# A change to a kernel

A Trainium2 kernel in Tile for eight cores. Each change is traced through the code before it is run; then its result is given, and at the end why.

## The inputs

From the reference program:

~~~python
kernel_name = 'mk_adj_ffn_d1_adj_r2_57984c'
~~~

The reference program's inputs, by name, type and shape, before any split over the cores:

~~~text
x: bfloat16 [4096, 128]
adj: bfloat16 [4096, 4096]
L0_gnn_kernel: bfloat16 [128, 128]
L0_gnn_bias: bfloat16 [128]
L0_gnn_beta: bfloat16 [4096]
L0_ffn_Wr: bfloat16 [128, 64]
L0_ffn_br: bfloat16 [64]
L0_ffn_W1: bfloat16 [64, 128, 256]
L0_ffn_b1: bfloat16 [64, 256]
L0_ffn_W2: bfloat16 [64, 256, 128]
L0_ffn_b2: bfloat16 [64, 128]
~~~

## The kernel

This version passes the check below.

~~~python
from concourse import mybir, bass
from concourse.libnrt import PhysicalAddress, get_dma_mask_from_physical, logical_to_physical_core_id
from concourse.masks import make_identity, make_upper_triangular
A = mybir.AluOpType
F = mybir.ActivationFunctionType
bf = mybir.dt.bfloat16
i32 = mybir.dt.int32
f32 = mybir.dt.float32
u32 = mybir.dt.uint32
C = 16
YW = 130
def input_shard_spec():
    rows = ("core_a", "core_b", "hbm")
    return {"x": (rows, None), "adj": (rows, None), "L0_gnn_beta": (rows,)}
def kernel(tc, ins, outs):
    nc = tc.nc
    out = outs[0]
    groups = [list(range(8))]
    with (
        tc.sbuf_pool(name="const", bufs=1) as cst,
        tc.sbuf_pool(name="work", bufs=1) as sb,
        tc.psum_pool(name="ps", bufs=1) as ps,
    ):
        gk = cst.tile([128, 128], bf, name="gk")
        x_lin = sb.tile([128, 4, 128], bf, name="x_lin")
        x_own = sb.tile([128, 4, 128], bf, name="x_own")
        adj = [sb.tile([128, 4096], bf, name=f"adj{t}") for t in range(2)]
        av = ins["adj"][0:256, :].rearrange("(p t) j -> p t j", t=2)
        def load_adj(q, t, h):
            q.dma_start(out=adj[t][:, h * 2048:(h + 1) * 2048], in_=av[:, t, h * 2048:(h + 1) * 2048])
        nc.scalar.dma_start(out=gk[:], in_=ins["L0_gnn_kernel"][:, :])
        nc.sync.dma_start(out=x_lin[:], in_=ins["x"].rearrange("(b p) f -> p b f", p=128))
        nc.scalar.preload_act_table_set("natural_log_exp_and_others")
        load_adj(nc.sync, 0, 0)
        nc.sync.dma_start(out=x_own[:].rearrange("p (h t) f -> p h t f", t=2), in_=ins["x"].rearrange("(h p t) f -> p h t f", h=2, t=2))
        beta_bf = cst.tile([128, 4], bf, name="beta_bf")
        nc.sync.dma_start(out=beta_bf[:].rearrange("p (h t) -> p h t", t=2), in_=ins["L0_gnn_beta"].rearrange("(h p t) -> p h t", h=2, t=2))
        wr_bf = cst.tile([128, 64], bf, name="wr_bf")
        nc.sync.dma_start(out=wr_bf[:], in_=ins["L0_ffn_Wr"][:, :])
        load_adj(nc.sync, 0, 1)
        nc.sync.dma_start(out=adj[1][:, 0:512], in_=av[:, 1, 0:512])
        gb = cst.tile([128, 128], bf, name="gb")
        def small_loads():
            nc.vector.memset(gb[0:1, 0:1], 0.0)
            nc.sync.dma_start(out=gb[:], in_=ins["L0_gnn_bias"][:].unsqueeze(0).to_broadcast([128, 128]))
            nc.sync.dma_start(out=br_bf[:], in_=ins["L0_ffn_br"][:].unsqueeze(0).to_broadcast([128, 64]))
            nc.sync.dma_start(out=b1r[:], in_=ins["L0_ffn_b1"][own8, :])
            nc.sync.dma_start(out=b2r[:], in_=ins["L0_ffn_b2"][own8, :])
        br_bf = cst.tile([128, 64], bf, name="br_bf")
        b1r = cst.tile([8, 256], bf, name="b1r")
        b2r = cst.tile([8, 128], bf, name="b2r")
        w1 = cst.tile([128, 8, 256], bf, name="w1")
        w2 = cst.tile([128, 8, 2, 128], bf, name="w2")
        sp_pid = nc.sync.partition_id()
        own8 = bass.ds(sp_pid * 8, 8)
        def load_w1():
            nc.sync.dma_start(out=w1[:], in_=ins["L0_ffn_W1"][own8, :, :].rearrange("e d h -> d e h"))
        def load_w2():
            nc.gpsimd.memset(w2[0:1, 0, 0, 0:1], 0.0)
            nc.sync.dma_start(out=w2[:], in_=ins["L0_ffn_W2"][own8, :, :].rearrange("e (p k) f -> p e k f", k=2))
        tailb = ps.tile([128, 4, 128], f32, name="tailb")
        turn = [0]
        own_tail = []
        def tail(w=128, b=0):
            if b == 2:
                if not own_tail:
                    own_tail.append(ps.tile([128, 4, 128], f32, name="pt", bufs=3))
                t = own_tail[0]
            else:
                t = tailb
            turn[0] += 1
            return t[:, turn[0] % 4, 0:w]
        def bank():
            return ps.tile([128, 512], f32, name="acc", bufs=2)
        warm = cst.tile([128, 128], bf, name="warm")
        idb = cst.tile([128, 128], bf, name="idb")
        eps = cst.tile([128, 1], f32, name="eps")
        cen = cst.tile([128, 128], bf, name="cen")
        idf = cst.tile([128, 128], f32, name="idf")
        tri = cst.tile([128, 128], bf, name="tri")
        iota_e = cst.tile([128, 64], f32, name="iota_e")
        iota_e1 = cst.tile([1, 64], f32, name="iota_e1")
        iota_c = cst.tile([128, 8, C, 8], bf, name="iota_c")
        ysend = sb.tile([128, 4, YW], bf, name="ysend")
        yself = sb.tile([128, 4, YW], bf, name="yself")
        def spin(n):
            idle = bank()
            for i in range(n):
                nc.tensor.matmul(idle[:, 0:128], lhsT=warm[:], rhs=warm[:], start=True, stop=True)
        def constants():
            nc.vector.memset(warm[:], 0.0)
            make_identity(nc, idb[:])
            nc.vector.memset(eps[:], 1e-5)
            nc.vector.memset(one[:], 1.0)
            nc.vector.memset(ysend[:, :, 128:YW], 1.0)
            for h in range(2):
                nc.gpsimd.memset(ev[h][:], 0.0)
            nc.vector.memset(yself[:, :, 128:YW], 1.0)
            spin(16)
            nc.vector.tensor_scalar(cen[:], idb[:], -1.0 / 128, None, op0=A.add)
        def more_constants():
            nc.gpsimd.tensor_copy(idf[:], idb[:])
            make_upper_triangular(nc, tri[:])
            nc.gpsimd.iota(iota_c[:], [[0, 8], [1, C], [0, 8]], base=1, channel_multiplier=0, allow_small_or_imprecise_dtypes=True)
            nc.gpsimd.iota(iota_e1[:], [[1, 64]], base=1, channel_multiplier=0, allow_small_or_imprecise_dtypes=True)
            nc.gpsimd.iota(iota_e[:], [[1, 64]], base=0, channel_multiplier=0, allow_small_or_imprecise_dtypes=True)
        def rstd_of(out_ap, var_ap):
            nc.scalar.activation(out_ap, var_ap, F.Ln, bias=eps[:, 0:1])
            nc.scalar.activation(out_ap, out_ap, F.Exp, scale=-0.5)
        yall = sb.tile([128, 8, 4 * YW], bf, name="yall")
        mk = lambda n: [sb.tile([128, 8, 2, C, 8], bf, name=f"{n}{h}") for h in range(2)]
        rx, sx, ry, sy = mk("rx"), mk("sx"), mk("ry"), mk("sy")
        ob = [sb.tile([128, 2, 128], bf, name=f"ob{h}") for h in range(2)]
        ev = [sb.tile([128, 8, 256], bf, name=f"ev{h}") for h in range(2)]
        flat = lambda t: t[:].rearrange("p r t c e -> p r (t c e)")
        xb = sb.tile([128, 4, 128], f32, name="xb")
        mv = sb.tile([128, 12, 2], f32, name="mv")
        rs = sb.tile([128, 12], f32, name="rs")
        kh = cst.tile([128, 128], bf, name="kh")
        kl = cst.tile([128, 128], bf, name="kl")
        wrc = cst.tile([128, 64], f32, name="wrc")
        xT = sb.tile([128, 512], bf, name="xT")
        def times_k(dst, cols, scale):
            pks = [ps.tile([128, 2, 128], f32, name="mm", bufs=2) for _ in range(2)]
            for b in range(4):
                pk = pks[b // 2][:, b % 2, :]
                nc.tensor.matmul(pk, lhsT=cols(b), rhs=kh[:], start=True, stop=False)
                nc.tensor.matmul(pk, lhsT=cols(b), rhs=kl[:], start=False, stop=True)
            for b in range(4):
                pk = pks[b // 2][:, b % 2, :]
                if b >= 2:
                    nc.scalar.activation(dst[:, b, 0:128], pk, F.Copy, scale=scale[:, b:b + 1])
                else:
                    nc.vector.tensor_scalar(dst[:, b, 0:128], pk, scale[:, b:b + 1], None, op0=A.mult)
        def four_stats(src, k):
            st = sb.tile([128, 4, 6], f32, name="st4", bufs=2)
            for b in range(4):
                nc.vector.bn_stats(st[:, b, :], src[:, b, :])
            for b in range(4):
                nc.vector.bn_aggr(mv[:, k + b, :], st[:, b, :])
        def own():
            pxT = ps.tile([128, 4, 128], bf, name="pt", bufs=3)
            pkc = tail()
            for b in range(4):
                nc.tensor.transpose(pxT[:, b, :], x_lin[:, b, :], idb[:])
            nc.tensor.matmul(pkc, lhsT=cen[:], rhs=gk[:], start=True, stop=True)
            nc.scalar.copy(xT[:], pxT[:].rearrange("p b q -> p (b q)"))
            st = sb.tile([128, 4, 6], f32, name="st4", bufs=2)
            for b in range(3):
                nc.vector.bn_stats(st[:, b, :], x_lin[:, b, :])
            nc.vector.tensor_copy(kh[:], pkc)
            nc.vector.bn_stats(st[:, 3, :], x_lin[:, 3, :])
            nc.vector.tensor_tensor(kl[:], pkc, kh[:], op=A.subtract)
            for b in range(4):
                nc.vector.bn_aggr(mv[:, b, :], st[:, b, :])
            rstd_of(rs[:, 0:4], mv[:, 0:4, 1])
            times_k(ysend, lambda b: xT[:, b * 128:(b + 1) * 128], rs[:, 0:4])
        def own_self():
            four_stats(x_own, 8)
            rstd_of(rs[:, 8:12], mv[:, 8:12, 1])
            times_k(yself, lambda b: xT[:].rearrange("f (h p t) -> f h t p", h=2, t=2)[:, b // 2, b % 2, :], rs[:, 8:12])
        beta = cst.tile([128, 4], f32, name="beta")
        br = cst.tile([128, 64], f32, name="br")
        dbeta = cst.tile([128, 4, 128], bf, name="dbeta")
        def own_rest():
            pw = tail(64)
            nc.tensor.matmul(pw, lhsT=cen[:], rhs=wr_bf[:], start=True, stop=True)
            nc.vector.tensor_copy(beta[:], beta_bf[:])
            for b in range(4):
                nc.vector.tensor_scalar(dbeta[:, b, :], idb[:], beta[:, b:b + 1], None, op0=A.mult)
            nc.vector.tensor_copy(wrc[:], pw)
            for b in range(4):
                nc.vector.tensor_tensor(xb[:, b, :], x_own[:, b, :], gb[:], op=A.add)
            nc.vector.tensor_copy(br[:], br_bf[:])
        aT = [sb.tile([128, 32, 128], bf, name=f"aT{t}") for t in range(2)]
        aT1 = sb.tile([128, 32, 256], bf, name="aTh")
        def T(b, g, dve):
            pt = ps.tile([128, 8, 128], bf, name="pt", bufs=3)
            for k in range(8):
                n = g * 8 + k
                nc.tensor.transpose(pt[:, k, :], adj[b][:, n * 128:(n + 1) * 128], idb[:])
            if dve:
                nc.vector.tensor_copy(aT[b][:, g * 8:(g + 1) * 8, :], pt[:])
            else:
                nc.scalar.copy(aT[b][:, g * 8:(g + 1) * 8, :], pt[:])
        def transposed_load(g):
            nc.sync.dma_start_transpose(aT1[:, g * 8:(g + 1) * 8, :], ins["adj"][256:512, g * 1024:(g + 1) * 1024])
        x1 = sb.tile([128, 4, 128], f32, name="x1")
        zb = sb.tile([128, 4, 128], bf, name="zb")
        sc = sb.tile([128, 4], f32, name="sc")
        ms = sb.tile([128, 4], f32, name="ms")
        S = [sb.tile([128, 8, C, 8], bf, name=f"S{b}") for b in range(4)]
        SG = [sb.tile([128, 8, C, 8], bf, name=f"SG{b}") for b in range(4)]
        m8 = sb.tile([128, 4, 8], f32, name="m8")
        lg = sb.tile([128, 4, 64], f32, name="lg")
        oh = sb.tile([128, 4, 2, 64], bf, name="oh")
        gt = sb.tile([128, 4, 64], bf, name="gt")
        gt2 = sb.tile([128, 4, 2, 64], bf, name="gt2")
        g = sb.tile([128, 3, 4], f32, name="g")
        gg = sb.tile([128, 4, 2], f32, name="gg")
        i8 = sb.tile([128, 4, 8], u32, name="i8")
        idx = sb.tile([128, 4, 2], f32, name="idx")
        one = cst.tile([128, 1], f32, name="one")
        sel = sb.tile([128, 4, 64], bf, name="sel")
        posm = sb.tile([128, 4, 64], bf, name="posm")
        accs = {}
        def Q(b, q):
            if q == 0:
                accs[b] = bank()
            pa = accs[b][:, 0:129]
            for n in range(q * 8, q * 8 + 8):
                r, c = divmod(n, 4)
                w = aT[b][:, n, :] if b < 2 else aT1[:, n, :].rearrange("p (q t) -> p t q", t=2)[:, b - 2, :]
                nc.tensor.matmul(pa, lhsT=w, rhs=yall[:, r, c * YW:c * YW + 129], start=(n == 0), stop=False)
            if q == 3:
                nc.tensor.matmul(pa, lhsT=dbeta[:, b, :], rhs=yself[:, b, 0:129], start=False, stop=True)
        def s0a(b):
            pa = accs.pop(b)
            nc.vector.reciprocal(sc[:, b:b + 1], pa[:, 128:129])
            nc.vector.scalar_tensor_tensor(x1[:, b, :], pa[:, 0:128], sc[:, b:b + 1], xb[:, b, :], op0=A.mult, op1=A.add)
        sts = {}
        def s0b(b):
            sts[b] = sb.tile([128, 6], f32, name="st", bufs=4)
            nc.vector.bn_stats(sts[b][:], x1[:, b, :])
        def s0c(b):
            nc.vector.bn_aggr(mv[:, 4 + b, :], sts.pop(b)[:])
        def s0(b):
            s0a(b), s0b(b), s0c(b)
        def over_slots(ap):
            return ap.rearrange("p (r e) -> p r e", r=8).unsqueeze(2).to_broadcast([128, 8, C, 8])
        pls = {}
        def s1a(b):
            pz = tail(128, b)
            nc.tensor.transpose(pz, x1[:, b, :], idf[:])
            pls[b] = sb.tile([128, 128], f32, name="xT1", bufs=2)
            nc.scalar.copy(pls[b][:], pz)
        def s1b(b):
            k = 4 + b
            rstd_of(rs[:, k:k + 1], mv[:, k, 1:2])
        def zs(b):
            k = 4 + b
            nc.gpsimd.tensor_scalar(zb[:, b, :], x1[:, b, :], mv[:, k, 0:1], rs[:, k:k + 1], op0=A.subtract, op1=A.mult)
        def zshift(b):
            k = 4 + b
            nc.gpsimd.tensor_scalar(ms[:, b:b + 1], mv[:, k, 0:1], rs[:, k:k + 1], -1.0, op0=A.mult, op1=A.mult)
        def zs_act(b):
            k = 4 + b
            nc.scalar.activation(zb[:, b, :], x1[:, b, :], F.Identity, bias=ms[:, b:b + 1], scale=rs[:, k:k + 1])
        def s1(b):
            s1a(b), s1b(b), zs(b)
        def s2a(b):
            pl = tail(64, b)
            nc.tensor.matmul(pl, lhsT=pls.pop(b)[:], rhs=wrc[:], start=True, stop=True)
            pls[b] = pl
        def s2b(b):
            k = 4 + b
            nc.vector.scalar_tensor_tensor(lg[:, b, :], pls.pop(b), rs[:, k:k + 1], br[:], op0=A.mult, op1=A.add)
        def s2c(b):
            nc.vector.max(m8[:, b, :], lg[:, b, :])
        def s2d(b):
            nc.vector.tensor_scalar(sel[:, b, :], lg[:, b, :], m8[:, b, 1:2], None, op0=A.is_ge)
        def s2(b):
            s2a(b), s2b(b), s2c(b), s2d(b)
        def s3a(b):
            pr = tail(64, b)
            nc.tensor.matmul(pr, lhsT=tri[:], rhs=sel[:, b, :], start=True, stop=True)
            pls[b] = pr
        def s3b(b):
            nc.vector.tensor_tensor(posm[:, b, :], pls.pop(b), sel[:, b, :], op=A.mult)
        def s3c(b, rr=slice(0, 8)):
            nc.vector.tensor_tensor(S[b][:, rr], iota_c[:, rr], over_slots(posm[:, b, :])[:, rr], op=A.is_equal)
        def s3(b):
            s3a(b), s3b(b), s3c(b)
        def s4(b, on_dve=(False, False)):
            h, t = divmod(b, 2)
            for g in range(2):
                pd = bank() if b == 3 else ps.tile([128, 512], f32, name="mm", bufs=2)
                nc.tensor.matmul(pd[:], lhsT=zb[:, b, :],
                                 rhs=S[b][:, g * 4:(g + 1) * 4].rearrange("p r c e -> p (r c e)"), start=True, stop=True)
                d = sx[h][:, g * 4:(g + 1) * 4, t].rearrange("p r c e -> p r (c e)")
                if on_dve[g]:
                    nc.vector.tensor_copy(d, pd[:].rearrange("p (r f) -> p r f", r=4))
                else:
                    nc.scalar.copy(d, pd[:].rearrange("p (r f) -> p r f", r=4))
        G = [sb.tile([128, 8, 128], bf, name=f"G{b}") for b in range(4)]
        def pick(h, eng):
            bs = slice(2 * h, 2 * h + 2)
            for b in (2 * h, 2 * h + 1):
                nc.vector.max_index(i8[:, b, :], m8[:, b, :], lg[:, b, :])
            eng.tensor_copy(idx[:, bs], i8[:, bs, 0:2])
            eng.tensor_tensor(
                oh[:, bs].rearrange("p t k e -> p (t k) e"),
                iota_e[:].unsqueeze(1).to_broadcast([128, 4, 64]),
                idx[:, bs].rearrange("p t k -> p (t k)").unsqueeze(2).to_broadcast([128, 4, 64]),
                op=A.is_equal,
            )
            nc.vector.tensor_tensor(g[:, 0, bs], m8[:, bs, 1], m8[:, bs, 0], op=A.subtract)
        def gates(h):
            gate_lo(h), gate_ln(h), gate_hi(h)
        def gate_lo(h):
            bs = slice(2 * h, 2 * h + 2)
            nc.scalar.activation(g[:, 1, bs], g[:, 0, bs], F.Exp)
        def gate_ln(h):
            bs = slice(2 * h, 2 * h + 2)
            nc.scalar.activation(g[:, 2, bs], g[:, 1, bs], F.Ln, bias=one[:, 0:1])
        def gate_hi(h):
            bs = slice(2 * h, 2 * h + 2)
            nc.scalar.activation(gg[:, bs, 0], g[:, 2, bs], F.Exp, scale=-1.0)
            nc.gpsimd.tensor_tensor(gg[:, bs, 1], g[:, 1, bs], gg[:, bs, 0], op=A.mult)
            nc.gpsimd.tensor_tensor(
                gt2[:, bs].rearrange("p t k e -> p (t k) e"),
                oh[:, bs].rearrange("p t k e -> p (t k) e"),
                gg[:, bs].rearrange("p t k -> p (t k)").unsqueeze(2).to_broadcast([128, 4, 64]),
                op=A.mult,
            )
            nc.gpsimd.tensor_tensor(gt[:, bs], gt2[:, bs, 0, :], gt2[:, bs, 1, :], op=A.add)
        def gated(b, eng, rr=slice(0, 8)):
            eng.tensor_tensor(SG[b][:, rr], S[b][:, rr], over_slots(gt[:, b, :])[:, rr], op=A.mult)
        pgs = {}
        def gate_turned(b, rr=range(8)):
            if b not in pgs:
                pgs[b] = ps.tile([128, 8, 128], bf, name="tailb") if b in (0, 1, 3) else ps.tile([128, 8, 128], bf, name="pt", bufs=3)
            for r in rr:
                nc.tensor.transpose(pgs[b][:, r, :], SG[b][:, r].rearrange("p c e -> p (c e)"), idb[:])
        def gate_out(b, eng):
            pg = pgs.pop(b)
            if eng is nc.scalar:
                eng.copy(G[b][:], pg[:])
            else:
                eng.tensor_copy(G[b][:], pg[:])
        def prep_gate(b, eng):
            gate_turned(b), gate_out(b, eng)
        bT = cst.tile([128, 3, 8], f32, name="bT")
        def biases():
            pb = ps.tile([128, 3, 8], bf, name="pt", bufs=3)
            for k in range(2):
                nc.tensor.transpose(pb[:, k, :], b1r[:].rearrange("e (h k) -> e k h", k=2)[:, k, :], idb[0:8, 0:8])
            nc.tensor.transpose(pb[:, 2, :], b2r[:], idb[0:8, 0:8])
            nc.vector.tensor_copy(bT[:], pb[:])
        hTs = {}
        def EA(h, e, act):
            mvg = rx[h][:, :, :, :, e].rearrange("p r t c -> p (r t c)")
            ph = ps.tile([128, 2, 256], f32, name="pt", bufs=3)
            hT = sb.tile([128, 2, 256], bf, name="hT", bufs=6)
            w1e = w1[:, e, :].rearrange("p (m k) -> p k m", k=2)
            for k in range(2):
                nc.tensor.matmul(ph[:, k, :], lhsT=w1e[:, k, :], rhs=mvg, start=True, stop=True)
            for k in range(2):
                if act:
                    nc.scalar.activation(hT[:, k, :], ph[:, k, :], F.Relu, bias=bT[:, k, e:e + 1])
                else:
                    nc.vector.tensor_scalar(hT[:, k, :], ph[:, k, :], bT[:, k, e:e + 1], 0.0, op0=A.add, op1=A.max)
            hTs[h, e] = hT
        def EB(h, e, act, beside=None):
            hT = hTs.pop((h, e))
            whole = bank() if e % 2 else ps.tile([128, 512], f32, name="mm", bufs=2)
            py, pf = whole[:, 0:256], whole[:, 256:257]
            for k in range(2):
                nc.tensor.matmul(py, lhsT=w2[:, e, k, :], rhs=hT[:, k, :], start=(k == 0), stop=(k == 1))
            if beside:
                beside(pf)
            d = sy[h][:, :, :, :, e].rearrange("p r t c -> p (r t c)")
            if not act:
                nc.vector.tensor_scalar(d, py, bT[:, 2, e:e + 1], None, op0=A.add)
            else:
                nc.scalar.activation(d, py, F.Identity, bias=bT[:, 2, e:e + 1])
            if beside is sum_tokens:
                nc.vector.tensor_copy(excess[:], pf)
            return pf
        ybs = {}
        def CT(b, split=True):
            h, t = divmod(b, 2)
            yb = sb.tile([128, 8, 128], bf, name="yb", bufs=2)
            parts = []
            for name, bufs, rr in (("pt", 3, range(0, 5)), ("mm", 2, range(5, 8))) if split else (("pt", 3, range(0, 8)),):
                py = ps.tile([128, len(rr), 128], bf, name=name, bufs=bufs)
                for j, r in enumerate(rr):
                    nc.tensor.transpose(py[:, j, :], ry[h][:, r, t].rearrange("p c e -> p (c e)"), idb[:])
                parts.append(py)
            ybs[b] = yb, parts
        def CE(b):
            yb, parts = ybs[b]
            if len(parts) == 1:
                nc.vector.tensor_copy(yb[:], parts[0][:])
            else:
                nc.vector.tensor_copy(yb[:, 0:5, :], parts[0][:])
                nc.scalar.copy(yb[:, 5:8, :], parts[1][:])
            ybs[b] = yb
        def set_flag(pf):
            nc.vector.tensor_scalar(flag[:], pf[0:1], 1.0, None, op0=A.min)
        pos = {}
        def CM(b):
            pos[b] = po = bank()[:, 0:128]
            yb = ybs.pop(b)
            for i, r in enumerate(range(8)):
                nc.tensor.matmul(po, lhsT=G[b][:, r, :], rhs=yb[:, r, :], start=(i == 0), stop=(i == 7))
        def CA(b):
            h, t = divmod(b, 2)
            nc.vector.tensor_tensor(ob[h][:, t, :], pos.pop(b), x1[:, b, :], op=A.add)
        cmax = sb.tile([1, 64], f32, name="cmax")
        ov = sb.tile([1, 64], f32, name="ov")
        past = sb.tile([128, 256], bf, name="past")
        excess = sb.tile([128, 1], f32, name="excess")
        flag = sb.tile([1, 1], i32, name="flag")
        cnt = sb.tile([1, 1], f32, name="cnt")
        nov = sb.tile([1, 1], i32, name="nov")
        def counts():
            pc = ps.tile([128, 512], f32, name="tailb")[0:1, 0:256]
            nc.tensor.matmul(pc, lhsT=tri[:, 127:128], rhs=sel[:].rearrange("p b e -> p (b e)"), start=True, stop=True)
            return pc
        def find_overflow():
            nc.gpsimd.tensor_scalar(past[:], posm[:].rearrange("p b e -> p (b e)"), -float(C), 0.0, op0=A.add, op1=A.max)
        def sum_tokens(pf):
            for k in range(2):
                nc.tensor.matmul(pf, lhsT=past[:, k * 128:(k + 1) * 128], rhs=tri[:, 127:128], start=(k == 0), stop=(k == 1))
        def sum_all(pf):
            nc.tensor.matmul(pf[0:1], lhsT=excess[:], rhs=one[:], start=True, stop=True)
        def overflow(some):
            with tc.If(some > 0):
                nc.vector.tensor_reduce(cmax[:], counts().rearrange("p (b e) -> p e b", b=4), axis=mybir.AxisListType.X, op=A.max)
                nc.vector.scalar_tensor_tensor(ov[:], cmax[:], C + 0.5, iota_e1[:], op0=A.is_gt, op1=A.mult)
                nc.vector.tensor_scalar(cmax[:], cmax[:], C + 0.5, None, op0=A.is_gt)
                nc.vector.tensor_reduce(cnt[:], cmax[:], axis=mybir.AxisListType.X, op=A.add)
                nc.vector.tensor_copy(nov[:], cnt[:])
                n = nc.values_load(nov[:], min_val=0, max_val=64)
                gov = sb.tile([128, 4, 64], f32, name="gov")
                zT = sb.tile([128, 512], bf, name="zT")
                pz = ps.tile([128, 4, 128], bf, name="pt", bufs=3)
                for b in range(4):
                    nc.tensor.transpose(pz[:, b, :], zb[:, b, :], idb[:])
                nc.vector.tensor_copy(zT[:], pz[:].rearrange("p b q -> p (b q)"))
                nc.vector.scalar_tensor_tensor(gov[:], posm[:], C + 0.5, gt[:], op0=A.is_gt, op1=A.mult)
                with tc.For_i(0, n, 1):
                    top = sb.tile([1, 8], f32, name="top")
                    topb = sb.tile([1, 1], bf, name="topb")
                    at = sb.tile([1, 1], i32, name="at")
                    nc.vector.max(top[:], ov[:])
                    nc.vector.tensor_copy(topb[:], top[:, 0:1])
                    nc.vector.tensor_scalar(at[:], top[:, 0:1], -1.0, None, op0=A.add)
                    nc.vector.scalar_tensor_tensor(ov[:], ov[:], top[:, 0:1], ov[:], op0=A.is_lt, op1=A.mult)
                    e = nc.values_load(at[:], engines=[mybir.EngineType.SP], min_val=0, max_val=63)
                    u1 = sb.tile([128, 256], bf, name="u1")
                    u2 = sb.tile([128, 2, 128], bf, name="u2")
                    c1b = sb.tile([128, 2], bf, name="c1b")
                    c1 = sb.tile([128, 2], f32, name="c1")
                    c2 = sb.tile([128, 128], bf, name="c2")
                    nc.sync.dma_start(out=u1[:], in_=ins["L0_ffn_W1"][bass.ds(e, 1), :, :].rearrange("o d h -> d (o h)"))
                    nc.sync.dma_start(out=u2[:], in_=ins["L0_ffn_W2"][bass.ds(e, 1), :, :].rearrange("o (p k) f -> p (o k) f", k=2))
                    nc.sync.dma_start(out=c1b[:], in_=ins["L0_ffn_b1"][bass.ds(e, 1), :].rearrange("o (p k) -> p (o k)", k=2))
                    nc.sync.dma_start(out=c2[:], in_=ins["L0_ffn_b2"][bass.ds(e, 1), :].to_broadcast([128, 128]))
                    pe = ps.tile([128, 512], f32, name="tailb")[:, 0:1]
                    col = sb.tile([128, 1], f32, name="col")
                    nc.tensor.matmul(pe, lhsT=tri[0:1, :], rhs=topb[:], start=True, stop=True)
                    nc.vector.tensor_scalar(col[:], pe, -1.0, None, op0=A.add)
                    one_e = sb.tile([128, 64], f32, name="one_e")
                    mine = sb.tile([128, 4, 64], f32, name="mine")
                    wt = sb.tile([128, 4], f32, name="wt")
                    nc.vector.tensor_scalar(one_e[:], iota_e[:], col[:, 0:1], None, op0=A.is_equal)
                    nc.vector.tensor_tensor(mine[:], gov[:], one_e[:].unsqueeze(1).to_broadcast([128, 4, 64]), op=A.mult)
                    nc.vector.tensor_reduce(wt[:], mine[:], axis=mybir.AxisListType.X, op=A.add)
                    nc.vector.tensor_copy(c1[:], c1b[:])
                    hO = sb.tile([128, 2, 512], bf, name="hO")
                    u1k = u1[:].rearrange("p (m k) -> p k m", k=2)
                    for k in range(2):
                        ph = ps.tile([128, 512], f32, name="mm", bufs=2)
                        nc.tensor.matmul(ph[:], lhsT=u1k[:, k, :], rhs=zT[:], start=True, stop=True)
                        nc.scalar.activation(hO[:, k, :], ph[:], F.Relu, bias=c1[:, k:k + 1])
                    py = ps.tile([128, 4, 128], f32, name="pt", bufs=3)
                    for b in range(4):
                        for k in range(2):
                            nc.tensor.matmul(py[:, b, :], lhsT=hO[:, k, b * 128:(b + 1) * 128], rhs=u2[:, k, :], start=(k == 0), stop=(k == 1))
                    yO = sb.tile([128, 4, 128], f32, name="yO")
                    nc.vector.tensor_tensor(yO[:], py[:], c2[:].unsqueeze(1).to_broadcast([128, 4, 128]), op=A.add)
                    for b in range(4):
                        nc.vector.scalar_tensor_tensor(x1[:, b, :], yO[:, b, :], wt[:, b:b + 1], x1[:, b, :], op0=A.mult, op1=A.add)
        E = mybir.EngineType
        D, ACT = False, True
        def gather(cc, dst, src, s):
            inc = cc.remote_dma_broadcast_einops(dst, src, remote_sem=cc.sems[s], repeat="R p f -> S p R f")
            cc.wait_inc(cc.sems[s], inc, acquire=[dst])
        def to_first(cc, dst, src, s):
            for arm in tc.SwitchCoreId([E.Pool], n=128):
                rank = arm.logical % 8
                chip = arm.logical - rank
                phys = [logical_to_physical_core_id(chip + r, arm.node_id_4) for r in range(8)]
                masks = [get_dma_mask_from_physical(p, phys[0]) for p in phys]
                pa = PhysicalAddress.from_phys(phys[0], node_id=arm.node_id_4)
                cc.remote_dma(dst[:, rank, :], src, remote_sem=cc.sems[s], pid=pa.pnc, routing_id=pa.rid, dma_engine_mask=masks[rank])
                if rank == 0:
                    cc.wait_inc(cc.sems[s], sum(m.bit_count() for m in masks), acquire=[dst])
        def a2a(cc, dst, src, s):
            inc = cc.remote_dma_broadcast_einops(flat(dst), flat(src), remote_sem=cc.sems[s], rearrange="R p S f -> S p R f")
            cc.wait_inc(cc.sems[s], inc, acquire=[flat(dst)])
        with tc.manual_schedule(engines={E.PE, E.DVE, E.Activation, E.Pool, E.SP}):
            with tc.collective(replica_groups=groups, shared_outs=[yall[:]], sems=1) as ca:
                constants()
                own()
                small_loads()
                gather(ca, yall[:], ysend[:].rearrange("p b f -> p (b f)"), 0)
            T(0, 0, True)
            own_self()
            T(0, 1, False)
            nc.scalar.dma_start(out=adj[1][:, 512:2048], in_=av[:, 1, 512:2048])
            T(0, 2, True), T(0, 3, False)
            more_constants()
            own_rest()
            nc.sync.dma_start_transpose(aT[1][:, 16:32, :], av[:, 1, 2048:4096])
            for g4 in range(4):
                transposed_load(g4)
            load_w1()
            spin(10)
            for q in range(4):
                Q(0, q)
            s0(0)
            T(1, 0, True)
            s1(0)
            T(1, 1, False)
            Q(1, 0)
            s2(0)
            Q(1, 1)
            s3(0)
            Q(1, 2), Q(1, 3)
            s0(1)
            Q(2, 0)
            s1(1)
            Q(3, 0)
            s2(1)
            s4(0, (False, False))
            s3(1)
            biases()
            Q(2, 1), Q(3, 1)
            pick(0, nc.vector)
            s4(1, (False, True))
            Q(2, 2)
            with tc.collective(
                replica_groups=groups,
                shared_outs=[flat(rx[0]), flat(rx[1]), flat(ry[0]), flat(ry[1]), ev[0][:], ev[1][:]],
                sems=6,
            ) as cc:
                a2a(cc, rx[0], sx[0], 0)
                load_w2()
                gates(0)
                lo, hi = slice(0, 4), slice(4, 8)
                Q(2, 3)
                s0(2)
                Q(3, 2), Q(3, 3)
                s1a(2), s1b(2)
                s0(3)
                gated(0, nc.gpsimd, lo)
                zs(2)
                s2a(2)
                s1a(3), s1b(3)
                zshift(3)
                gated(0, nc.gpsimd, hi)
                s2b(2), s2c(2), s2d(2)
                EA(0, 0, ACT)
                s2a(3)
                s3a(2)
                s2b(3), s3b(2), s2c(3)
                s3c(2, lo)
                s2d(3)
                zs_act(3)
                EA(0, 1, ACT)
                s3a(3)
                s3c(2, hi), s3b(3), s3c(3, lo), s3c(3, hi)
                s4(2, (False, False))
                gate_turned(0, range(0, 4))
                s4(3, (False, True))
                gate_turned(0, range(4, 8))
                a2a(cc, rx[1], sx[1], 1)
                gated(1, nc.gpsimd)
                for n in range(2, 14):
                    EA(n // 8, n % 8, n % 2 == 0)
                    if n == 3:
                        gate_out(0, nc.vector)
                    if n == 8:
                        gate_hi(1)
                        gated(2, nc.gpsimd)
                    if n == 13:
                        set_flag(pf)
                    if 2 < n < 13:
                        pf = EB((n - 3) // 8, (n - 3) % 8, n not in (3, 9, 11), {9: sum_tokens, 12: sum_all}.get(n))
                    if n == 3:
                        pick(1, nc.vector)
                        find_overflow()
                    if n == 6:
                        gate_lo(1)
                    if n == 7:
                        gate_ln(1)
                        gate_turned(1)
                    if n == 10:
                        a2a(cc, ry[0], sy[0], 2)
                        gated(3, nc.gpsimd)
                EA(1, 6, ACT)
                EB(1, 2, ACT)
                EA(1, 7, D)
                EB(1, 3, ACT)
                some = nc.values_load(flag[:], min_val=0, max_val=1)
                EB(1, 4, D)
                EB(1, 5, ACT)
                EB(1, 6, D)
                gate_turned(2, range(0, 4))
                EB(1, 7, ACT)
                a2a(cc, ry[1], sy[1], 3)
                CT(0, False)
                CE(0)
                gate_out(1, nc.scalar)
                CT(1)
                CE(1)
                gate_turned(2, range(4, 8))
                CM(0)
                gate_out(2, nc.scalar)
                prep_gate(3, nc.vector)
                CM(1)
                overflow(some)
                CA(0), CA(1)
                ovw = out.rearrange("(r h p t) f -> h p r (t f)", r=8, h=2, t=2)
                to_first(cc, ev[0][:], ob[0][:].rearrange("p b f -> p (b f)"), 4)
                with tc.If(sp_pid == 0):
                    nc.sync.dma_start(out=ovw[0], in_=ev[0][:])
                CT(2), CE(2)
                CT(3), CE(3)
                CM(2), CM(3)
                CA(2), CA(3)
                to_first(cc, ev[1][:], ob[1][:].rearrange("p b f -> p (b f)"), 5)
                with tc.If(sp_pid == 0):
                    nc.sync.dma_start(out=ovw[1], in_=ev[1][:])
~~~

## The check

Each version is built for the chip and then run in the instruction-level simulator with its race detector on. The run must end, and the outputs must be finite and agree with the reference within bounds. A version can fail by a data race, a semaphore race, a deadlock, NaN or inf, wrong values, a read of memory that it has not written, or a refusal by the build. The simulator fills memory that was never written with NaN and refuses most reads of bytes that still belong to an earlier tile. Tile gives a tile its slot at its first write; tiles of one tag take their slots in the order in which the code first writes them, while other ready work may be reordered; a deadlock over slots is found when the kernel is built.

## Change 1, to the kernel above

~~~diff
--- before.py
+++ after.py
@@ -405,7 +405,7 @@
         cnt = sb.tile([1, 1], f32, name="cnt")
         nov = sb.tile([1, 1], i32, name="nov")
         def counts():
-            pc = ps.tile([128, 512], f32, name="tailb")[0:1, 0:256]
+            pc = bank()[0:1, 0:256]
             nc.tensor.matmul(pc, lhsT=tri[:, 127:128], rhs=sel[:].rearrange("p b e -> p (b e)"), start=True, stop=True)
             return pc
         def find_overflow():
@@ -425,7 +425,7 @@
                 n = nc.values_load(nov[:], min_val=0, max_val=64)
                 gov = sb.tile([128, 4, 64], f32, name="gov")
                 zT = sb.tile([128, 512], bf, name="zT")
-                pz = ps.tile([128, 4, 128], bf, name="pt", bufs=3)
+                pz = ps.tile([128, 4, 128], bf, name="acc", bufs=2)
                 for b in range(4):
                     nc.tensor.transpose(pz[:, b, :], zb[:, b, :], idb[:])
                 nc.vector.tensor_copy(zT[:], pz[:].rearrange("p b q -> p (b q)"))
@@ -448,7 +448,7 @@
                     nc.sync.dma_start(out=u2[:], in_=ins["L0_ffn_W2"][bass.ds(e, 1), :, :].rearrange("o (p k) f -> p (o k) f", k=2))
                     nc.sync.dma_start(out=c1b[:], in_=ins["L0_ffn_b1"][bass.ds(e, 1), :].rearrange("o (p k) -> p (o k)", k=2))
                     nc.sync.dma_start(out=c2[:], in_=ins["L0_ffn_b2"][bass.ds(e, 1), :].to_broadcast([128, 128]))
-                    pe = ps.tile([128, 512], f32, name="tailb")[:, 0:1]
+                    pe = bank()[:, 0:1]
                     col = sb.tile([128, 1], f32, name="col")
                     nc.tensor.matmul(pe, lhsT=tri[0:1, :], rhs=topb[:], start=True, stop=True)
                     nc.vector.tensor_scalar(col[:], pe, -1.0, None, op0=A.add)
@@ -465,7 +465,7 @@
                         ph = ps.tile([128, 512], f32, name="mm", bufs=2)
                         nc.tensor.matmul(ph[:], lhsT=u1k[:, k, :], rhs=zT[:], start=True, stop=True)
                         nc.scalar.activation(hO[:, k, :], ph[:], F.Relu, bias=c1[:, k:k + 1])
-                    py = ps.tile([128, 4, 128], f32, name="pt", bufs=3)
+                    py = ps.tile([128, 4, 128], f32, name="acc", bufs=2)
                     for b in range(4):
                         for k in range(2):
                             nc.tensor.matmul(py[:, b, :], lhsT=hO[:, k, b * 128:(b + 1) * 128], rhs=u2[:, k, :], start=(k == 0), stop=(k == 1))
@@ -595,7 +595,6 @@
                 EB(1, 2, ACT)
                 EA(1, 7, D)
                 EB(1, 3, ACT)
-                some = nc.values_load(flag[:], min_val=0, max_val=1)
                 EB(1, 4, D)
                 EB(1, 5, ACT)
                 EB(1, 6, D)
@@ -603,16 +602,16 @@
                 EB(1, 7, ACT)
                 a2a(cc, ry[1], sy[1], 3)
                 CT(0, False)
+                CT(1)
+                overflow(nc.values_load(flag[:], min_val=0, max_val=1))
                 CE(0)
                 gate_out(1, nc.scalar)
-                CT(1)
                 CE(1)
                 gate_turned(2, range(4, 8))
                 CM(0)
                 gate_out(2, nc.scalar)
                 prep_gate(3, nc.vector)
                 CM(1)
-                overflow(some)
                 CA(0), CA(1)
                 ovw = out.rearrange("(r h p t) f -> h p r (t f)", r=8, h=2, t=2)
                 to_first(cc, ev[0][:], ob[0][:].rearrange("p b f -> p (b f)"), 4)
~~~

### Trace

1. The hunks, in order.
 - `counts()`: `pc` moves from tag `tailb` (1 bank) to `acc` (2 banks).
 - `pz` in `overflow` moves from `pt` (3) to `acc`.
 - `pe` in the loop moves from `tailb` to `acc`.
 - `py` in the loop moves from `pt` to `acc`.
 - `some = nc.values_load(flag[:]...)` leaves its place after `EB(1, 3, ACT)`.
 - `CT(1)` moves ahead of `CE(0)`; the load and `overflow` follow `CT(1)`; the old `overflow(some)` after `CM(1)` goes.

2. Bank total: `tailb` 1, `pt` 3, `acc` 2, `mm` 2, which is 8 banks of 2 KiB. `pc`, `pe` and `py` are 128 x 512 fp32, exactly 2048 bytes; `pz` is 4 x 128 x 2 = 1024 bytes. No tag grows.

3. What is live when the If opens? `gate_turned(1)` wrote `pgs[1]` into `tailb` at n = 7, and `gate_out(1, nc.scalar)` now stands after the If, so `tailb` is held throughout. In `pt`: `pgs[2]` from `gate_turned(2, range(0, 4))`, the part of `CT(0, False)`, and the 0..4 part of `CT(1)`. That is 3 of 3. In `mm`: the 5..7 part of `CT(1)`, 1 of 2. In `acc`: `CM(0)` and `CM(1)` now come later, so no `pos` tile; the last user is `EB(1, 7, ACT)`, evacuated by its own activation before.

4. Does any line inside `overflow` still ask for `tailb` or `pt`? The PSUM tiles there are `pc`, `pz`, `pe`, `ph`, `py`. Four are `acc` and `ph` is `mm`. None needs the two full tags, so no wait inside the If points at a reader after it.

5. `acc` by hand. `pc` takes one slot and is finished by `tensor_reduce(cmax...)`. `pz` takes a slot and is finished by the copy into `zT`. Loop trip 1: `pe` is read into `col`, then `py` is written by eight matmuls and read into `yO`. At most two are open. A middle trip and the last repeat this, with the back edge's barrier between trips.

6. `mm` in the loop: two `ph` tiles per trip but only one free slot. Can the second wait for ever? `ph` k = 0 is written, and `nc.scalar.activation(hO[:, k, :], ph[:]...)` reads it before k = 1 is written in code order. Slots come from a free pool, so k = 1 takes the slot k = 0 gave back. PE waits for ACT, and ACT's activation needs only the k = 0 matmul and `c1`. No cycle; merely less overlap. Trip 2 finds the same slot free.

7. Three `pt` tiles open before `CE(0)`: can `CT(1)` get its third? The earlier holders are the `ph` of `EA(1, 6)` and `EA(1, 7)`, both drained by the Relu steps issued before `EB(1, 6)` and `EB(1, 7)`. The next `pt` request is `CT(2)`, after `CE(0)`, `CE(1)` and `gate_out(2)`. That closes it.

8. `yb` has `bufs=2`: `CT(0)` and `CT(1)` each create one, first written in `CE(0)` and `CE(1)`, read in `CM(0)` and `CM(1)`. `CM(0)` frees the first before `CE(2)`. `ybs[0]` and `ybs[1]` are separate keys.

9. Is the moved load still after its writer? `set_flag(pf)` runs at n = 13 with `pf` from `EB` at n = 12, where `sum_all` wrote it. `flag` is written once only, so a later load returns the same value.

10. Are the inputs of `overflow` ready earlier? `sel`, `posm`, `zb` are written before the expert loop. `gt` for b 2 and 3 comes from `gate_hi(1)` at n = 8. `x1` is updated in the If and read next by `CA(0)` and `CA(1)`, still after it; `CM` does not touch `x1`. The sum is unchanged.

11. `pgs[2]` is half written before the If and completed after. Could the gap spoil bits or data? These are bf16 transposes, which overwrite and never accumulate; its bank is its own `pt` slot, untouched in the If. `SG[2]` and `idb` are not rewritten there.

12. Bank collisions: DVE or ACT reading in the loop share a bank only with the matmul of the same tile or of a tile on the same slot, and the build orders those. `CT(1)` reads `ry[0]`, acquired through semaphore 2; the wait for semaphore 3 guards `ry[1]`, still read first in `CT(2)`.

13. Legality: `pz` is a bf16 transpose of bf16 operands, one bank; `pe` is fp32 from partition 0. Both are read by DVE as sole PSUM input.

14. The riskiest access is the second `ph` on the single free `mm` slot, closed by the activation that drains the first. The forecast is that the check passes.

Verdict before the run: it passes the check (chance of passing: 82 in 100).

### Result

The version deadlocked.

~~~text
concourse.bass_interp.DeadlockException: Deadlock detected!
Tile mm_985 (needed by I-904, BassTileConditionalBlock from kernel.py::419) is waiting for a slot of tag 'mm' (without tag= or offset=, a tile's tag is its name) of pool 'ps' (bufs=2); only 1 of that tag's slots is held (by mm_886), but this control-flow block can't start until as many are free as its body uses.
If the tiles on a line above must be live at the same time, raise bufs= for their tag or give some of them another tag.
Core 0, ins I-1006, InstTensorCopy from kernel.py::384 deadlocked waiting for instruction I-904, BassTileConditionalBlock from kernel.py::419 to start in instruction I-1006
Core 0, ins I-1007, InstTensorCopy from kernel.py::328 deadlocked waiting for instruction I-904, BassTileConditionalBlock from kernel.py::419 to start in instruction I-1007
Core 0, ins I-1008, InstTensorCopy from kernel.py::386 deadlocked waiting for instruction I-1006, InstTensorCopy from kernel.py::384 to start in instruction I-1008
Core 0, ins I-1009, InstTensorCopy from kernel.py::387 deadlocked waiting for instruction I-1006, InstTensorCopy from kernel.py::384 to start in instruction I-1009
Core 0, ins I-1009, InstTensorCopy from kernel.py::387 deadlocked waiting for instruction I-1007, InstTensorCopy from kernel.py::328 to start in instruction I-1009
Core 0, ins I-1010, InstMatmult from kernel.py::324 deadlocked waiting for instruction I-904, BassTileConditionalBlock from kernel.py::419 to start in instruction I-1010
Core 0, ins I-1011, InstMatmult from kernel.py::324 deadlocked waiting for instruction I-1010, InstMatmult from kernel.py::324 to start in instruction I-1011
Core 0, ins I-1012, InstMatmult from kernel.py::324 deadlocked waiting for instruction I-1011, InstMatmult from kernel.py::324 to start in instruction I-1012
Core 0, ins I-1013, InstMatmult from kernel.py::324 deadlocked waiti
~~~

## Trying a fix

The message says that I-904, the conditional block opened in `overflow`, needs a slot of tag `mm` for mm_985, that `bufs=2`, and that mm_886 holds one. Counted in the code, the body writes two `ph` tiles, so it uses both slots. The holder is the 5..7 part of `CT(1)`, read only by `nc.scalar.copy(yb[:, 5:8, :], parts[1][:])` in `CE(1)`. The change puts `CT(1)` before the If and leaves `CE(1)` behind it: the block waits for the copy, and I-1009 waits through I-1006 and I-1007 for I-904. Step 6 counted slots tile by tile, but a block needs them free at entry. The repair chosen here leaves `mm` empty there. `CT(1, False)` does so with its one `pt` tile and keeps the early transposes; moving `CE(1)` up would alter more of the order. The message is cut at the end.

~~~diff
--- before.py
+++ after.py
@@ -603,5 +603,5 @@
                 a2a(cc, ry[1], sy[1], 3)
                 CT(0, False)
-                CT(1)
+                CT(1, False)
                 overflow(nc.values_load(flag[:], min_val=0, max_val=1))
                 CE(0)
~~~

With one part, `CT(1)` takes no `mm` slot, so both are free at the If. Its tile is 8 x 128 bf16, 2048 bytes, one bank, and `pt` stays at three of three with `pgs[2]` and `CT(0)`; the body uses neither `pt` nor `tailb`. `acc` has both slots free at entry, though four tiles pass through them in the body. `CE` already handles one part. The remaining risk is a fault hidden by this one, in `acc` or in the moved load. Chance of passing: 88 in 100.

The patched version passed the check.

The run confirms that the build accepts the order with `CT(1, False)` and that the outputs pass; the patched version was not run on a chip. The patch cures the fault for the check: nothing in `mm` is held over the If, and the early transposes stay. It gives up the split of the copy in `CE(1)`, which becomes one DVE copy. Moving `CE(1)` ahead of the If would also empty `mm`, but no run tested that.

## Why change 1 failed

The rule comes from the message: a control-flow block "can't start until as many are free as its body uses". In the first kernel the four `CT` and `CE` calls for blocks 0 and 1 all precede `overflow(some)`, so both `mm` slots were free there. The `acc` slots were held by `CM(0)` and `CM(1)`, but that body asked for no `acc`.

On a chip. The build stops while the instructions are being ordered, so no program exists and nothing reaches a chip.

The trace in hindsight. Step 6 went wrong. It asked the right question, "two `ph` tiles per trip but only one free slot", and closed it with "k = 1 takes the slot k = 0 gave back". That looked only at how slots are handed out tile by tile inside the If, not at what the block needs free at its start. Tile schedules an If as a discrete unit.

Step 3 already held the deciding count, `mm` at 1 of 2, with the reader in `CE(1)` after the If. Step 4 named `ph` as `mm` and then tested only "the two full tags"; it left out the block's own start, which depended on `CE(1)`.

Step 14 rested on step 6. The `pt`, `tailb` and `acc` counts in steps 3, 5 and 7 hold against the code, and the patched version relies on them: its `CT(1)` tile takes the third `pt` slot, as step 3 had counted.

To carry over. When a control-flow block moves ahead of the readers of tiles written before it, count for each tag the slots held across the block by tiles that its body does not use plus the slots its whole body uses, and compare the sum with `bufs`. That one slot could serve both `ph` tiles in turn did not lower the two slots that this block needed free at its start.
